# A change to a kernel

A Trainium2 kernel in raw Bass. Each change is traced through the code before it is run; then its result is given, and at the end why.

## The inputs

From the reference program:

~~~python
kernel_name = 'mk_adj_preln_d2_adj_128_8f1b4a'
~~~

The reference program's inputs, by name, type and shape:

~~~text
x: float32 [16, 1024, 128]
adj: float32 [1024, 1024]
L0_gnn_weight: float32 [128, 128]
L0_gnn_bias: float32 [128]
L1_gnn_w3_w: float32 [128, 256]
L1_gnn_w3_b: float32 [128]
L1_gnn_u3_w: float32 [128, 128]
L1_gnn_u3_b: float32 [128]
L1_gnn_w4_w: float32 [128, 256]
L1_gnn_w4_b: float32 [128]
L1_gnn_w5_w: float32 [128, 256]
L1_gnn_w5_b: float32 [128]
L1_gnn_u5_w: float32 [128, 128]
L1_gnn_u5_b: float32 [128]
~~~

## The kernel

This version passes the check below. Lines that stand in the diff are not repeated here, as marked.

~~~python
import concourse.bass as bass
from concourse import mybir
from contextlib import ExitStack
def gnn_kernel(nc, x, adj, w0, b0, w3, b3, u3, c3, w4, b4, w5, b5, u5, c5, out):
    F32 = mybir.dt.float32
    F32R = mybir.dt.float32r
    I32 = mybir.dt.int32
    ACT = mybir.ActivationFunctionType
    ALU = mybir.AluOpType
    BATCHES, NODES, D = x.shape
    P = 128
    BLOCKS = NODES // P
    HALF = NODES // 2
    HB = BLOCKS // 2
    PAIRS = BATCHES // 2
    STEPS = 5
    HRS = 2 + 2 * STEPS
    LAST = HRS - 1
    QS = 2 * STEPS
    EPS = 1e-5
# ... lines 21 to 27 stand in the diff
    ctx = ExitStack()
    with ctx:
        def sb(name, shape, dt=F32):
            return ctx.enter_context(nc.sbuf_tensor(name, shape, dt))
        def two(name, shape, dt=F32):
            return [sb(f"{name}_{s}", shape, dt) for s in range(2)]
        def bank(name):
            return ctx.enter_context(nc.psum_tensor(name, [P, HALF], F32))
        def sem(name):
# ... lines 37 to 46 stand in the diff
        BZ, BR, BV, B0 = range(4)
        bias_in = sb("bias_in", [P, 6])
        bias = sb("bias", [P, 4])
        x_in = two("x_in", [P, BLOCKS, D])
        x1 = two("x1", [P, BLOCKS, D])
        y = two("y", [P, BLOCKS, D])
        nh_hi = two("nh_hi", [P, BLOCKS, D], F32R)
        nh_lo = two("nh_lo", [P, BLOCKS, D], F32R)
        h = two("h", [P, NODES])
        h_hi = two("h_hi", [P, NODES], F32R)
        h_lo = two("h_lo", [P, NODES], F32R)
        z = two("z", [P, NODES])
        stats = two("stats", [P, BLOCKS, 6])
        mean2 = two("mean2", [P, BLOCKS])
        gap = two("gap", [P, BLOCKS])
        rstd = two("rstd", [P, BLOCKS])
        var_eps = two("var_eps", [P, BLOCKS])
        newton = two("newton", [P, BLOCKS])
        shift = two("shift", [P, BLOCKS])
        m_hi = sb("m_hi", [P, NODES], F32R)
        m_lo = sb("m_lo", [P, NODES], F32R)
        hu = sb("hu", [P, NODES])
        rh = sb("rh", [P, NODES])
# ... lines 70 to 82 stand in the diff
        w_hi_done = sem("w_hi_done")
        w_lo_done = sem("w_lo_done")
        bias_done = sem("bias_done")
        adjT_done = sem("adjT_done")
        adj_hi_done = sem("adj_hi_done")
        adj_lo_done = sem("adj_lo_done")
# ... lines 89 to 95 stand in the diff
        v_done = sem("v_done")
        l0_done = sem("l0_done")
        yT_done = sem("yT_done")
        m_hi_done = sem("m_hi_done")
        nh_hi_done = sem("nh_hi_done")
        hu_copied = sem("hu_copied")
        r_ready = sem("r_ready")
        z_ready = sem("z_ready")
        rh_hi_done = sem("rh_hi_done")
        cand_ready = sem("cand_ready")
        h_hi_done = sem("h_hi_done")
        l0_ready = sem("l0_ready")
        y0_ready = sem("y0_ready")
        y_copied = sem("y_copied")
        m_lo_done = sem("m_lo_done")
        nh_lo_done = sem("nh_lo_done")
        r_sum = sem("r_sum")
        z_sum = sem("z_sum")
        rh_done = sem("rh_done")
        rh_lo_done = sem("rh_lo_done")
        diff_done = sem("diff_done")
        zdiff_done = sem("zdiff_done")
        h_ready = sem("h_ready")
        h_lo_done = sem("h_lo_done")
        x1_ready = sem("x1_ready")
        out_ready = sem("out_ready")
        stats_done = sem("stats_done")
        halves_done = sem("halves_done")
        gap_done = sem("gap_done")
        var_done = sem("var_done")
        shift_done = sem("shift_done")
        y1_ready = sem("y1_ready")
        rsqrt_op = sem("rsqrt_op")
        def cols(half):
            return slice(half * HALF, (half + 1) * HALF)
        def blks(half):
            return slice(half * HB, (half + 1) * HB)
# ... lines 133 to 157 stand in the diff
        @block.sync
        def _(sp):
            def load_x(p, slot):
                sp.dma_start(x_in[slot][:, :, :].rearrange("p b d -> p (b d)"),
                             x_dram[bass.ds(2 * p + slot, 1), :, :].rearrange("n p f -> p (n f)")
                             ).then_inc(x_loaded[slot], 16)
            def store(p, slot):
# ... lines 165 to 177 stand in the diff
                for slot in range(2):
                    sp.wait_ge(x1_ready, 2 * (2 * p + slot + 1))
                    load_x(p + 1, slot)
                for slot in range(2):
                    store(p, slot)
            for slot in range(2):
                store(PAIRS - 1, slot)
            for slot in range(2):
                sp.wait_ge(stored[slot], 16 * (PAIRS + 1))
        @block.gpsimd
        def _(pool):
            pool.memset(ident[:, :], 0.0).then_inc(ident_done, 1)
            pool.wait_ge(ident_done, 1)
            pool.affine_select(out=ident[:, :], in_=ident[:, :], compare_op=ALU.not_equal, fill=1.0, base=0,
                               pattern=[[-1, P]], channel_multiplier=1).then_inc(ident_done, 1)
# ... lines 193 to 216 stand in the diff
                        pe.wait_ge(nh_hi_done, 2 * g + k // HB + 1)
                        pe.wait_ge(nh_lo_done, 2 * g + k // HB + 1)
                    for n, (a, b) in enumerate(((nh_hi, adj_hi), (nh_hi, adj_lo), (nh_lo, adj_hi))):
                        last = nc.tensor.matmul(ps_m[half][:, :], a[slot][:, k, :], b[:, k, cols(half)],
                                                start=(k == 0 and n == 0), stop=(k == BLOCKS - 1 and n == 2))
                if blocks[-1] == BLOCKS - 1:
                    last.then_inc(big_done, 1)
            def product(bank_out, w, a_hi, a_lo, half, start=True, stop=True):
                c = cols(half)
# ... lines 226 to 238 stand in the diff
                pe.wait_ge(y1_ready, n + 1)
                for half in range(2):
                    for k in range(HB):
                        last = nc.tensor.transpose(ps_v[half][:, k * P:(k + 1) * P],
                                                   y[slot][:, half * HB + k, :], ident[:, :])
                    last.then_inc(yT_done, 1)
            def finish_candidate(q):
                for half in range(2):
                    pe.wait_ge(rh_hi_done, 2 * q + half + 1)
                    pe.wait_ge(rh_lo_done, 2 * q + half + 1)
# ... lines 249 to 262 stand in the diff
                    transpose_h(other, ps_v)
# ... lines 264 to 269 stand in the diff
                    transpose_h(other, ps_v)
                big(slot, g, 1, range(HB, BLOCKS))
# ... lines 272 to 296 stand in the diff
                for half in range(2):
                    product(ps_u[half], UZR, h_hi[slot], h_lo[slot], half).then_inc(hu_done, 1)
                    pe.wait_ge(m_hi_done, 2 * g + half + 1)
                    pe.wait_ge(m_lo_done, 2 * g + half + 1)
# ... lines 301 to 307 stand in the diff
                if j == 2:
                    pe.wait_ge(y_copied, 2 * n_l0(p, 2))
                elif pending == "step":
                    pe.wait_ge(nh_hi_done, 2 * (g + 2))
                    pe.wait_ge(nh_lo_done, 2 * (g + 2))
                for half in range(2):
                    product(ps_v[half], WV, m_hi, m_lo, half, stop=False)
# ... lines 315 to 343 stand in the diff
                for b in range(HB):
                    last = nc.scalar.activation(y[slot][:, b, :], source[:, b, :], ACT.Identity,
                                                bias=shift[slot][:, b:b + 1], scale=rstd[slot][:, b:b + 1])
                last.then_inc(y0_ready, 1)
                for half, ready in enumerate((y0_ready, y1_ready)):
# ... lines 349 to 354 stand in the diff
            def candidate(q):
                for half in range(2):
# ... lines 357 to 376 stand in the diff
                    normalise(p, 0, 1)
                elif j in (1, 2):
                    normalise(p, 1, other)
                elif not final:
                    normalise(p + 1, 0, 0)
                round_m(g, 1)
                if j in (1, 2):
                    for half in range(2):
# ... lines 385 to 400 stand in the diff
                for half in range(2):
                    act.wait_ge(hu_done, 2 * q + half + 1)
                    nc.scalar.activation(hu[:, cols(half)], ps_u[half][:, :], ACT.Copy).then_inc(hu_copied, 1)
                for half in range(2):
                    c = cols(half)
                    act.wait_ge(r_sum, 2 * q + half + 1)
                    nc.scalar.activation(rh[:, c], rh[:, c], ACT.Sigmoid, bias=bias[:, BR:BR + 1]
                                         ).then_inc(r_ready, 1)
                for half in range(2):
                    c = cols(half)
                    act.wait_ge(rh_done, 2 * q + half + 1)
                    nc.scalar.activation(rh_hi[:, c], rh[:, c], ACT.Copy).then_inc(rh_hi_done, 1)
# ... lines 413 to 443 stand in the diff
                for b in range(BLOCKS):
                    last = nc.vector.bn_stats(stats[slot][:, b, :], source[slot][:, b, :])
                last.then_inc(stats_done, 1)
                dve.wait_ge(stats_done, n + 1)
                st = stats[slot]
                nc.vector.tensor_add(mean2[slot][:, :], st[:, :, 1], st[:, :, 4])
                nc.vector.tensor_sub(gap[slot][:, :], st[:, :, 1], st[:, :, 4])
                nc.vector.tensor_add(var_eps[slot][:, :], st[:, :, 2], st[:, :, 5]).then_inc(halves_done, 1)
                dve.wait_ge(halves_done, n + 1)
                nc.vector.scalar_tensor_tensor(out=gap[slot][:, :], in0=gap[slot][:, :], scalar=0.25,
                                               in1=gap[slot][:, :], op0=ALU.mult, op1=ALU.mult
                                               ).then_inc(gap_done, 1)
                dve.wait_ge(gap_done, n + 1)
                nc.vector.scalar_tensor_tensor(out=var_eps[slot][:, :], in0=var_eps[slot][:, :], scalar=1.0 / D,
                                               in1=gap[slot][:, :], op0=ALU.mult, op1=ALU.add
                                               ).then_inc(var_done, 1)
                dve.wait_ge(var_done, n + 1)
                v, t, r = var_eps[slot], newton[slot], rstd[slot]
                c = RSQRT_OPS * n
                nc.vector.tensor_scalar(v[:, :], v[:, :], EPS, None, ALU.add).then_inc(rsqrt_op, 1)
                dve.wait_ge(rsqrt_op, c + 1)
                nc.vector.tensor_scalar(r[:, :].bitcast(I32), v[:, :].bitcast(I32), -0.5, RSQRT_GUESS,
                                        ALU.mult, ALU.add).then_inc(rsqrt_op, 1)
                for k in range(NEWTON_STEPS):
                    dve.wait_ge(rsqrt_op, c + 3 * k + 2)
                    nc.vector.tensor_mul(t[:, :], r[:, :], r[:, :]).then_inc(rsqrt_op, 1)
                    dve.wait_ge(rsqrt_op, c + 3 * k + 3)
                    nc.vector.scalar_tensor_tensor(out=t[:, :], in0=t[:, :], scalar=-0.5, in1=v[:, :],
                                                   op0=ALU.mult, op1=ALU.mult).then_inc(rsqrt_op, 1)
                    dve.wait_ge(rsqrt_op, c + 3 * k + 4)
                    nc.vector.scalar_tensor_tensor(out=r[:, :], in0=t[:, :], scalar=1.5, in1=r[:, :],
                                                   op0=ALU.add, op1=ALU.mult).then_inc(rsqrt_op, 1)
                dve.wait_ge(rsqrt_op, c + RSQRT_OPS)
                nc.vector.scalar_tensor_tensor(out=shift[slot][:, :], in0=mean2[slot][:, :], scalar=-0.5,
                                               in1=rstd[slot][:, :], op0=ALU.mult, op1=ALU.mult
                                               ).then_inc(shift_done, 1)
                dve.wait_ge(shift_done, n + 1)
                for b in range(HB, BLOCKS):
                    last = nc.vector.tensor_scalar(y[slot][:, b, :], source[slot][:, b, :], r[:, b:b + 1],
                                                   shift[slot][:, b:b + 1], ALU.mult, ALU.add)
                last.then_inc(y1_ready, 1)
            def split_y(g, slot):
                for half in range(2):
                    dve.wait_ge(nh_hi_done, 2 * g + half + 1)
                    nc.vector.scalar_tensor_tensor(out=flat(nh_lo[slot], half), in0=flat(y[slot], half),
                                                   scalar=0.0, in1=flat(nh_hi[slot], half).bitcast(F32),
                                                   op0=ALU.max, op1=ALU.subtract).then_inc(nh_lo_done, 1)
            def rest_m(g, half):
# ... lines 492 to 503 stand in the diff
                    nc.vector.tensor_mul(cand[:, c], cand[:, c], z[slot][:, c]).then_inc(zdiff_done, 1)
                for half in range(2):
# ... lines 506 to 537 stand in the diff
                    for half in range(2):
# ... lines 539 to 553 stand in the diff
                    c = cols(half)
                    dve.wait_ge(hu_copied, 2 * q + half + 1)
# ... lines 556 to 562 stand in the diff
                    nc.vector.tensor_mul(rh[:, c], rh[:, c], h[slot][:, c]).then_inc(rh_done, 1)
                for half in range(2):
                    c = cols(half)
                    dve.wait_ge(rh_hi_done, 2 * q + half + 1)
                    nc.vector.tensor_sub(rh_lo[:, c], rh[:, c], rh_hi[:, c].bitcast(F32)).then_inc(rh_lo_done, 1)
                dve.wait_ge(z_done, 2 * (q + 1))
                for half in range(2):
# ... lines 570 to 581 stand in the diff
    import numpy as _np
    import concourse.bacc as _bacc
    from concourse import mybir as _mybir
    from concourse.bass_utils import run_bass_kernel_spmd as _run
    nc = _bacc.Bacc("TRN2", target_bir_lowering=False, num_devices=1)
    arrays, args = {}, []
    for name in _INS:
        a = _np.ascontiguousarray(inputs[name])
        arrays[f"in_{name}_dram"] = a
        args.append(nc.dram_tensor(f"in_{name}_dram", a.shape, _mybir.dt.from_np(a.dtype), kind="ExternalInput").ap())
    shape = inputs["x"].shape
    args.append(nc.dram_tensor("out_0_dram", shape, _mybir.dt.float32, kind="ExternalOutput").ap())
    gnn_kernel(nc, *args)
    r = _run(nc, [arrays], core_ids=[0])
    return r.results[0]["out_0_dram"]
~~~

## The check

Each version is built for the chip and then run in the instruction-level simulator with its race detector on. The run must end, and the outputs must be finite and agree with the reference within bounds. A version can fail by a data race, a semaphore race, a deadlock, NaN or inf, wrong values, a read of memory that it has not written, or a refusal by the build. The simulator fills memory that was never written with NaN and refuses most reads of bytes that still belong to an earlier tile.

## Change 1, to the kernel above

~~~diff
--- before.py
+++ after.py
@@ -21,7 +21,6 @@
     NEWTON_STEPS = 3
     RSQRT_OPS = 2 + 3 * NEWTON_STEPS
     RSQRT_GUESS = float(0x5F3759DF)
-    RING = 4
     x_dram = x.rearrange("n (p b) d -> n p (b d)", b=BLOCKS)
     out_dram = out.rearrange("n (p b) d -> n p (b d)", b=BLOCKS)
     adj_dram = adj.rearrange("(p b) m -> b p m", b=BLOCKS)
@@ -37,10 +36,9 @@
             return ctx.enter_context(nc.semaphore(name))
         adj_hi = sb("adj_hi", [P, BLOCKS, NODES], F32R)
         adj_lo = sb("adj_lo", [P, BLOCKS, NODES], F32R)
-        adj_in = sb("adj_in", [P, RING, NODES])
+        adj_in = sb("adj_in", [P, BLOCKS, NODES])
         ident = sb("ident", [P, P])
         L0, WZ, WR, WV, UZR, UV = range(6)
-        w_in = sb("w_in", [P, 8, D])
         w_raw = sb("w_raw", [P, 6, D])
         w_hi = sb("w_hi", [P, 6, D], F32R)
         w_lo = sb("w_lo", [P, 6, D], F32R)
@@ -70,13 +68,14 @@
         rh_hi = sb("rh_hi", [P, NODES], F32R)
         rh_lo = sb("rh_lo", [P, NODES], F32R)
         cand = sb("cand", [P, NODES])
+        w_in = cand[:, 0:6 * D].rearrange("p (k d) -> p k d", d=D)
         ps_m = [bank("ps_m0"), bank("ps_m1")]
         ps_v = [bank("ps_v0"), bank("ps_v1")]
         ps_u = [bank("ps_u0"), bank("ps_u1")]
         ps_r = [bank("ps_r0"), bank("ps_r1")]
-        ps_adj = ps_r + ps_v
+        ps_adj = ps_r + ps_v + ps_u
         weights_in = sem("weights_in")
-        adj_in_done = [sem(f"adj_in_done{k}") for k in range(RING)]
+        adj_in_done = [sem(f"adj_in_done{k}") for k in range(BLOCKS)]
         ident_done = sem("ident_done")
         w_sum = sem("w_sum")
         wT_done = sem("wT_done")
@@ -89,7 +88,9 @@
         x_loaded = [sem(f"x_loaded{s}") for s in range(2)]
         stored = [sem(f"stored{s}") for s in range(2)]
         big_done = sem("big_done")
-        h_done = sem("hT_done")
+        h_done = sem("h_done")
+        h0_end_done = sem("h0_end_done")
+        h1_end_done = sem("h1_end_done")
         hu_done = sem("hu_done")
         r_done = sem("r_done")
         z_done = sem("z_done")
@@ -133,25 +134,34 @@
         def flat(t, half):
             return t[:, blks(half), :].rearrange("p b d -> p (b d)")
         def pair_schedule(eng, half_round):
-            def rest_of_pair(p):
-                for j in (1, 2, 3):
-                    half_round(p, j, 0)
+            def layer0(p):
+                half_round(p, 0, 0)
+                half_round(p, 1, 0)
+            def layer1(p):
+                half_round(p, 2, 0)
+                half_round(p, 3, 0)
                 with eng.Fori(0, STEPS - 2) as i:
                     half_round(p, 4, i)
                     half_round(p, 5, i)
                 half_round(p, LAST - 1, 0)
                 half_round(p, LAST, 0)
-            half_round(0, 0, 0)
+            layer0(0)
             with eng.Fori(0, PAIRS - 1) as p:
-                rest_of_pair(p)
-                half_round(p + 1, 0, 0)
-            rest_of_pair(PAIRS - 1)
+                layer1(p)
+                layer0(p + 1)
+            layer1(PAIRS - 1)
+        def before_all(p):
+            return type(p) is int and p == 0
+        def after_all(p):
+            return type(p) is int and p == PAIRS - 1
         def n_all(p, j, i):
             return HRS * p + (j + 2 * i)
         def n_steps(p, j, i):
             return QS * p + (max(j - 2, 0) + 2 * i)
         def n_l0(p, j):
             return 2 * p + min(j, 2)
+        def n_turned(p, j, i):
+            return (HRS - 2) * p + (j - 1 + 2 * i)
         def n_norms(p, layer, slot):
             return 4 * p + 2 * layer + slot
         block = ctx.enter_context(nc.Block())
@@ -165,13 +175,17 @@
                 sp.wait_ge(out_ready, 2 * (2 * p + slot + 1))
                 sp.dma_start(out_dram[bass.ds(2 * p + slot, 1), :, :].rearrange("n p f -> p (n f)"),
                              x1[slot][:, :, :].rearrange("p b d -> p (b d)")).then_inc(stored[slot], 16)
+            load_x(0, 0)
             for b in range(BLOCKS):
-                if b >= RING:
-                    sp.wait_ge(adjT_done, 2 * (b - RING + 1))
-                sp.dma_start(adj_in[:, b % RING, :], adj_dram[b, :, :]).then_inc(adj_in_done[b % RING], 16)
-                if b == RING - 1:
-                    load_x(0, 0)
-                    load_x(0, 1)
+                sp.dma_start(adj_in[:, b, :], adj_dram[b, :, :]).then_inc(adj_in_done[b], 16)
+            load_x(0, 1)
+            for n, w in enumerate((w3, w4, w5)):
+                sp.dma_start(w_in[:, 2 * n:2 * n + 2, :], w.rearrange("o (a c) -> o a c", a=2)
+                             ).then_inc(weights_in, 16)
+            for k, w in ((UZR, u3), (UV, u5), (L0, w0)):
+                sp.dma_start(w_raw[:, k, :], w).then_inc(weights_in, 16)
+            for n, v in enumerate((b3, c3, b4, b5, c5, b0)):
+                sp.dma_start(bias_in[:, n:n + 1], v.rearrange("(d a) -> d a", a=1)).then_inc(weights_in, 16)
             for slot in range(2):
                 sp.sem_inc(stored[slot], 16)
             with sp.Fori(0, PAIRS - 1) as p:
@@ -193,24 +207,28 @@
         @block.tensor
         def _(pe):
             pe.wait_ge(ident_done, 2)
-            for b in range(BLOCKS):
-                pe.wait_ge(adj_in_done[b % RING], 16 * (b // RING + 1))
-                source = adj_in[:, b % RING, :].rearrange("p (q k) -> p k q", k=BLOCKS)
-                for half in range(2):
-                    if b >= 2:
-                        pe.wait_ge(adj_hi_done, 2 * (b - 2) + half + 1)
-                        pe.wait_ge(adj_lo_done, 2 * (b - 2) + half + 1)
+            def transpose_adj(b):
+                pe.wait_ge(adj_in_done[b], 16)
+                source = adj_in[:, b, :].rearrange("p (q k) -> p k q", k=BLOCKS)
+                for half in range(2):
+                    if b >= 3:
+                        pe.wait_ge(adj_hi_done, 2 * (b - 3) + half + 1)
+                        pe.wait_ge(adj_lo_done, 2 * (b - 3) + half + 1)
                     for k in range(HB):
-                        last = nc.tensor.transpose(ps_adj[2 * (b % 2) + half][:, k * P:(k + 1) * P],
+                        last = nc.tensor.transpose(ps_adj[2 * (b % 3) + half][:, k * P:(k + 1) * P],
                                                    source[:, half * HB + k, :], ident[:, :])
                     last.then_inc(adjT_done, 1)
-            pe.wait_ge(w_sum, 1)
-            for k in range(1, 6):
-                last = nc.tensor.transpose(ps_u[k // 5][:, (k - 1) % 4 * D:((k - 1) % 4 + 1) * D],
-                                           w_raw[:, k, :], ident[:, :])
-            last.then_inc(wT_done, 1)
-            pe.wait_ge(adj_hi_done, 2 * BLOCKS)
-            pe.wait_ge(adj_lo_done, 2 * BLOCKS)
+            def transpose_weights():
+                pe.wait_ge(w_sum, 1)
+                pe.wait_ge(adj_lo_done, 2 * BLOCKS)
+                for k in range(1, 6):
+                    last = nc.tensor.transpose(ps_u[k // 5][:, (k - 1) % 4 * D:((k - 1) % 4 + 1) * D],
+                                               w_raw[:, k, :], ident[:, :])
+                last.then_inc(wT_done, 1)
+            for b in range(BLOCKS - 2):
+                transpose_adj(b)
+            pe.wait_ge(adj_hi_done, BLOCKS)
+            pe.wait_ge(adj_lo_done, BLOCKS)
             def big(slot, g, half, blocks):
                 for k in blocks:
                     if half == 0 and k % HB == 0:
@@ -226,13 +244,13 @@
                 nc.tensor.matmul(bank_out[:, :], w_hi[:, w, :], a_hi[:, c], start=start, stop=False)
                 nc.tensor.matmul(bank_out[:, :], w_hi[:, w, :], a_lo[:, c], start=False, stop=False)
                 return nc.tensor.matmul(bank_out[:, :], w_lo[:, w, :], a_hi[:, c], start=False, stop=stop)
-            def transpose_h(slot, banks):
+            def transpose_h(slot, banks, done=h_done):
                 for half in range(2):
                     for k in range(HB):
                         c = (half * HB + k) * P
                         last = nc.tensor.transpose(banks[half][:, k * P:(k + 1) * P], h[slot][:, c:c + P],
                                                    ident[:, :])
-                    last.then_inc(h_done, 1)
+                    last.then_inc(done, 1)
             def transpose_y(p, slot):
                 n = n_norms(p, 1, slot)
                 pe.wait_ge(y0_ready, n + 1)
@@ -249,14 +267,16 @@
                     product(ps_v[half], UV, rh_hi, rh_lo, half, start=False).then_inc(v_done, 1)
             def half_round(p, j, i):
                 slot, g, q = j % 2, n_all(p, j, i), n_steps(p, j, i)
-                first = type(p) is int and p == 0 and j == 0
+                first = before_all(p) and j == 0
                 other = 1 - slot
                 pending = "none" if first else "layer 0" if j in (1, 2) else "last step" if j in (0, LAST) else "step"
                 cut = 2 if pending == "layer 0" else HB
                 if pending == "last step" and j == 0:
                     pe.wait_ge(out_ready, 4 * p - 2)
                 big(slot, g, 0, range(cut))
-                if pending == "layer 0":
+                if first:
+                    transpose_adj(BLOCKS - 2)
+                elif pending == "layer 0":
                     pe.wait_ge(l0_ready, 2 * n_l0(p, j))
                     if j == 2:
                         pe.wait_ge(y_copied, 2 * n_l0(p, 1))
@@ -264,6 +284,10 @@
                 elif pending != "none":
                     finish_candidate(q - 1)
                 big(slot, g, 0, range(cut, BLOCKS))
+                if first:
+                    transpose_adj(BLOCKS - 1)
+                    transpose_weights()
+                    pe.wait_ge(adj_hi_done, 2 * BLOCKS)
                 big(slot, g, 1, range(HB))
                 if pending == "step":
                     pe.wait_ge(h_ready, 2 * q)
@@ -272,25 +296,27 @@
                 if pending == "layer 0":
                     transpose_y(p, other)
                 if j < 2:
-                    if pending == "last step":
-                        pe.wait_ge(h_ready, 2 * q)
-                        transpose_h(other, ps_v)
                     if j == 1:
                         pe.wait_ge(l0_ready, 2 * n_l0(p, 1))
-                    elif not first:
+                    elif first:
+                        pe.wait_ge(w_hi_done, 2)
+                        pe.wait_ge(w_lo_done, 2)
+                    else:
                         pe.wait_ge(z_sum, q)
+                    if j == 1 and not before_all(p):
+                        pe.wait_ge(h_ready, 2 * q)
                         pe.wait_ge(r_sum, 2 * q)
+                        transpose_h(slot, ps_r, h1_end_done)
                     for half in range(2):
                         pe.wait_ge(m_hi_done, 2 * g + half + 1)
                         pe.wait_ge(m_lo_done, 2 * g + half + 1)
                         product(ps_u[half], L0, m_hi, m_lo, half).then_inc(l0_done, 1)
-                    if pending == "last step":
-                        pe.wait_ge(out_ready, 4 * p)
                     return
                 pe.wait_ge(h_hi_done, q + 1)
                 pe.wait_ge(h_lo_done, q + 1)
                 if j == 2:
                     pe.wait_ge(l0_ready, 2 * n_l0(p, 2))
+                    pe.wait_ge(stored[1], 16 * (p + 1))
                 else:
                     pe.wait_ge(z_sum, q)
                     pe.wait_ge(r_sum, 2 * q)
@@ -301,7 +327,7 @@
                     product(ps_r[half], WR, m_hi, m_lo, half).then_inc(r_done, 1)
                 if pending == "last step":
                     pe.wait_ge(h_ready, 2 * q)
-                    transpose_h(other, ps_m)
+                    transpose_h(other, ps_m, h0_end_done)
                 for half in range(2):
                     pe.wait_ge(hu_copied, 2 * q + half + 1)
                     product(ps_u[half], WZ, m_hi, m_lo, half).then_inc(z_done, 1)
@@ -315,29 +341,23 @@
             pair_schedule(pe, half_round)
             finish_candidate(QS * PAIRS - 1)
             pe.wait_ge(h_ready, 2 * QS * PAIRS)
-            transpose_h(1, ps_v)
+            transpose_h(1, ps_v, h1_end_done)
         @block.scalar
         def _(act):
-            for n, w in enumerate((w3, w4, w5)):
-                act.dma_start(w_in[:, 2 * n:2 * n + 2, :], w.rearrange("o (a c) -> o a c", a=2)
-                              ).then_inc(weights_in, 16)
-            act.dma_start(w_raw[:, UZR, :], u3).then_inc(weights_in, 16)
-            act.dma_start(w_raw[:, UV, :], u5).then_inc(weights_in, 16)
-            act.dma_start(w_raw[:, L0, :], w0).then_inc(weights_in, 16)
-            for n, v in enumerate((b3, c3, b4, b5, c5, b0)):
-                act.dma_start(bias_in[:, n:n + 1], v.rearrange("(d a) -> d a", a=1)).then_inc(weights_in, 16)
-            for b in range(BLOCKS):
+            nc.scalar.preload_act_table(ACT.Sigmoid)
+            def round_adj(b):
                 for half in range(2):
                     act.wait_ge(adjT_done, 2 * b + half + 1)
                     nc.scalar.activation(adj_hi[:, blks(half), b * P:(b + 1) * P],
-                                         ps_adj[2 * (b % 2) + half][:, :].rearrange("p (k q) -> p k q", q=P),
+                                         ps_adj[2 * (b % 3) + half][:, :].rearrange("p (k q) -> p k q", q=P),
                                          ACT.Copy).then_inc(adj_hi_done, 1)
-            act.wait_ge(weights_in, 12 * 16)
-            nc.scalar.activation(w_hi[:, L0, :], w_raw[:, L0, :], ACT.Copy).then_inc(w_hi_done, 1)
-            act.wait_ge(wT_done, 1)
-            nc.scalar.activation(w_hi[:, 1:5, :].rearrange("p k d -> p (k d)"), ps_u[0][:, :], ACT.Copy)
-            nc.scalar.activation(w_hi[:, 5, :], ps_u[1][:, 0:D], ACT.Copy).then_inc(w_hi_done, 1)
-            act.wait_ge(bias_done, 1)
+            def round_weights():
+                act.wait_ge(weights_in, 12 * 16)
+                nc.scalar.activation(w_hi[:, L0, :], w_raw[:, L0, :], ACT.Copy).then_inc(w_hi_done, 1)
+                act.wait_ge(wT_done, 1)
+                nc.scalar.activation(w_hi[:, 1:5, :].rearrange("p k d -> p (k d)"), ps_u[0][:, :], ACT.Copy)
+                nc.scalar.activation(w_hi[:, 5, :], ps_u[1][:, 0:D], ACT.Copy).then_inc(w_hi_done, 1)
+                act.wait_ge(bias_done, 1)
             def normalise(p, layer, slot):
                 source, n = (x_in, x1)[layer][slot], n_norms(p, layer, slot)
                 act.wait_ge(shift_done, n + 1)
@@ -349,6 +369,10 @@
                     act.wait_ge(ready, n + 1)
                     nc.scalar.activation(flat(nh_hi[slot], half), flat(y[slot], half), ACT.Relu
                                          ).then_inc(nh_hi_done, 1)
+            def round_first_h(p, j):
+                act.wait_ge(y_copied, 2 * n_l0(p, j))
+                nc.scalar.activation(h_hi[j - 1][:, :], h[j - 1][:, :], ACT.Copy
+                                     ).then_inc(h_hi_done, 1)
             def round_m(g, half):
                 act.wait_ge(big_done, 2 * g + half + 1)
                 nc.scalar.activation(m_hi[:, cols(half)], ps_m[half][:, :], ACT.Copy).then_inc(m_hi_done, 1)
@@ -357,20 +381,25 @@
                     act.wait_ge(v_done, 2 * q + half + 1)
                     nc.scalar.activation(cand[:, cols(half)], ps_v[half][:, :], ACT.Tanh,
                                          bias=bias[:, BV:BV + 1]).then_inc(cand_ready, 1)
+            round_adj(0)
             normalise(0, 0, 0)
+            for b in range(1, BLOCKS - 1):
+                round_adj(b)
             def half_round(p, j, i):
                 slot, g, q = j % 2, n_all(p, j, i), n_steps(p, j, i)
-                first = type(p) is int and p == 0 and j == 0
-                final = type(p) is int and p == PAIRS - 1
+                first, final = before_all(p) and j == 0, after_all(p)
                 other = 1 - slot
                 if j > 2 or (j == 0 and not first):
                     candidate(q - 1)
                 round_m(g, 0)
+                if first:
+                    round_adj(BLOCKS - 1)
+                    round_weights()
                 if 3 <= j < LAST:
                     act.wait_ge(h_ready, 2 * q)
                     nc.scalar.activation(h_hi[other][:, :], h[other][:, :], ACT.Copy).then_inc(h_hi_done, 1)
                     for half in range(2):
-                        act.wait_ge(h_done, 2 * (g - 1) + half + 1)
+                        act.wait_ge(h_done, 2 * n_turned(p, j, i) + half + 1)
                         nc.scalar.activation(flat(nh_hi[other], half), ps_v[half][:, :], ACT.Copy
                                              ).then_inc(nh_hi_done, 1)
                 elif j == 0:
@@ -385,16 +414,16 @@
                         act.wait_ge(yT_done, 2 * n_l0(p, other) + half + 1)
                         nc.scalar.activation(h[other][:, cols(half)], ps_v[half][:, :], ACT.Relu
                                              ).then_inc(y_copied, 1)
-                    act.wait_ge(y_copied, 2 * n_l0(p, j))
-                    nc.scalar.activation(h_hi[other][:, :], h[other][:, :], ACT.Copy).then_inc(h_hi_done, 1)
                 if j < 2:
                     for half in range(2):
                         act.wait_ge(l0_done, 2 * n_l0(p, j) + half + 1)
                         nc.scalar.activation(h[slot][:, cols(half)], ps_u[half][:, :], ACT.Identity,
                                              bias=bias[:, B0:B0 + 1]).then_inc(l0_ready, 1)
-                    if j == 0 and not first:
-                        act.wait_ge(z_sum, q)
-                        act.wait_ge(h_ready, 2 * q)
+                    if j == 1:
+                        round_first_h(p, j)
+                        if not before_all(p):
+                            act.wait_ge(z_sum, q)
+                            act.wait_ge(h_ready, 2 * q)
                     return
                 if j > 2:
                     act.wait_ge(z_sum, q)
@@ -413,31 +442,35 @@
                 act.wait_ge(z_sum, q + 1)
                 nc.scalar.activation(z[slot][:, :], z[slot][:, :], ACT.Sigmoid, bias=bias[:, BZ:BZ + 1]
                                      ).then_inc(z_ready, 1)
+                if j == 2:
+                    round_first_h(p, j)
             pair_schedule(act, half_round)
             candidate(QS * PAIRS - 1)
         @block.vector
         def _(dve):
-            dve.wait_ge(weights_in, 12 * 16)
-            nc.vector.tensor_add(w_raw[:, WZ:WV + 1, :], w_in[:, 0:6:2, :], w_in[:, 1:6:2, :]
-                                 ).then_inc(w_sum, 1)
-            nc.vector.tensor_add(bias[:, BZ:BZ + 1], bias_in[:, 0:1], bias_in[:, 1:2])
-            nc.vector.tensor_add(bias[:, BR:BR + 1], bias_in[:, 2:3], bias_in[:, 1:2])
-            nc.vector.tensor_add(bias[:, BV:BV + 1], bias_in[:, 3:4], bias_in[:, 4:5])
-            nc.vector.tensor_copy(bias[:, B0:B0 + 1], bias_in[:, 5:6]).then_inc(bias_done, 1)
-            for b in range(BLOCKS):
+            def rest_adj(b):
                 for half in range(2):
                     dve.wait_ge(adj_hi_done, 2 * b + half + 1)
                     part = (slice(None), blks(half), slice(b * P, (b + 1) * P))
-                    nc.vector.tensor_sub(adj_lo[part], ps_adj[2 * (b % 2) + half][:, :].rearrange("p (k q) -> p k q", q=P),
-                                         adj_hi[part].bitcast(F32)).then_inc(adj_lo_done, 1)
-            dve.wait_ge(w_hi_done, 1)
-            nc.vector.tensor_sub(w_lo[:, L0, :], w_raw[:, L0, :], w_hi[:, L0, :].bitcast(F32)
-                                 ).then_inc(w_lo_done, 1)
-            dve.wait_ge(w_hi_done, 2)
-            nc.vector.tensor_sub(w_lo[:, 1:5, :].rearrange("p k d -> p (k d)"), ps_u[0][:, :],
-                                 w_hi[:, 1:5, :].rearrange("p k d -> p (k d)").bitcast(F32))
-            nc.vector.tensor_sub(w_lo[:, 5, :], ps_u[1][:, 0:D], w_hi[:, 5, :].bitcast(F32)
-                                 ).then_inc(w_lo_done, 1)
+                    nc.vector.tensor_sub(adj_lo[part], ps_adj[2 * (b % 3) + half][:, :].rearrange(
+                        "p (k q) -> p k q", q=P), adj_hi[part].bitcast(F32)).then_inc(adj_lo_done, 1)
+            def sum_weights():
+                dve.wait_ge(weights_in, 12 * 16)
+                nc.vector.tensor_add(w_raw[:, WZ:WV + 1, :], w_in[:, 0:6:2, :], w_in[:, 1:6:2, :]
+                                     ).then_inc(w_sum, 1)
+                nc.vector.tensor_add(bias[:, BZ:BZ + 1], bias_in[:, 0:1], bias_in[:, 1:2])
+                nc.vector.tensor_add(bias[:, BR:BR + 1], bias_in[:, 2:3], bias_in[:, 1:2])
+                nc.vector.tensor_add(bias[:, BV:BV + 1], bias_in[:, 3:4], bias_in[:, 4:5])
+                nc.vector.tensor_copy(bias[:, B0:B0 + 1], bias_in[:, 5:6]).then_inc(bias_done, 1)
+            def rest_weights():
+                dve.wait_ge(w_hi_done, 1)
+                nc.vector.tensor_sub(w_lo[:, L0, :], w_raw[:, L0, :], w_hi[:, L0, :].bitcast(F32)
+                                     ).then_inc(w_lo_done, 1)
+                dve.wait_ge(w_hi_done, 2)
+                nc.vector.tensor_sub(w_lo[:, 1:5, :].rearrange("p k d -> p (k d)"), ps_u[0][:, :],
+                                     w_hi[:, 1:5, :].rearrange("p k d -> p (k d)").bitcast(F32))
+                nc.vector.tensor_sub(w_lo[:, 5, :], ps_u[1][:, 0:D], w_hi[:, 5, :].bitcast(F32)
+                                     ).then_inc(w_lo_done, 1)
             def layernorm(p, layer, slot):
                 n = n_norms(p, layer, slot)
                 source = x_in if layer == 0 else x1
@@ -492,12 +525,13 @@
                 dve.wait_ge(m_hi_done, 2 * g + half + 1)
                 nc.vector.tensor_sub(m_lo[:, cols(half)], ps_m[half][:, :], m_hi[:, cols(half)].bitcast(F32)
                                      ).then_inc(m_lo_done, 1)
-            def new_state(slot, q):
-                dve.wait_ge(z_ready, q + 1)
+            def new_state_begin(slot, q):
                 for half in range(2):
                     c = cols(half)
                     dve.wait_ge(cand_ready, 2 * q + half + 1)
                     nc.vector.tensor_sub(cand[:, c], cand[:, c], h[slot][:, c]).then_inc(diff_done, 1)
+            def new_state_end(slot, q):
+                dve.wait_ge(z_ready, q + 1)
                 for half in range(2):
                     c = cols(half)
                     dve.wait_ge(diff_done, 2 * q + half + 1)
@@ -506,32 +540,57 @@
                     c = cols(half)
                     dve.wait_ge(zdiff_done, 2 * q + half + 1)
                     nc.vector.tensor_add(h[slot][:, c], h[slot][:, c], cand[:, c]).then_inc(h_ready, 1)
-            def output(slot, g, banks):
-                for half in range(2):
-                    dve.wait_ge(h_done, 2 * g + half + 1)
+            def rest_first_h(p, j):
+                dve.wait_ge(h_hi_done, QS * p + j)
+                nc.vector.tensor_sub(h_lo[j - 1][:, :], h[j - 1][:, :], h_hi[j - 1][:, :].bitcast(F32)
+                                     ).then_inc(h_lo_done, 1)
+            def output(p, slot, banks):
+                for half in range(2):
+                    dve.wait_ge((h0_end_done, h1_end_done)[slot], 2 * p + half + 1)
                     nc.vector.tensor_add(flat(x1[slot], half), flat(x1[slot], half), banks[half][:, :]
                                          ).then_inc(out_ready, 1)
-            for slot in range(2):
-                dve.wait_ge(x_loaded[slot], 16)
-                layernorm(0, 0, slot)
+            dve.wait_ge(x_loaded[0], 16)
+            layernorm(0, 0, 0)
+            for b in range(HB):
+                rest_adj(b)
             split_y(0, 0)
+            sum_weights()
+            for b in range(HB, BLOCKS - 1):
+                rest_adj(b)
             def half_round(p, j, i):
                 slot, g, q = j % 2, n_all(p, j, i), n_steps(p, j, i)
                 other = 1 - slot
-                first = type(p) is int and p == 0 and j == 0
-                final = type(p) is int and p == PAIRS - 1
+                first, final = before_all(p) and j == 0, after_all(p)
                 if j in (1, 2):
+                    if j == 1 and not before_all(p):
+                        new_state_end(1, q - 1)
                     dve.wait_ge(stored[other], 16 * (p + 1))
                     for half in range(2):
-                        dve.wait_ge(h_done, 2 * (g - 1) + half + 1)
+                        dve.wait_ge(h_done, 2 * n_turned(p, j, i) + half + 1)
                         nc.vector.tensor_add(flat(x1[other], half), flat(x_in[other], half), ps_v[half][:, :]
                                              ).then_inc(x1_ready, 1)
                     dve.wait_ge(x1_ready, 2 * n_l0(p, j))
                     layernorm(p, 1, other)
-                elif not first:
-                    new_state(other, q - 1)
-                rest_m(g, 0)
-                if 3 <= j < LAST:
+                    rest_m(g, 0)
+                    split_y(g + 1, other)
+                    rest_m(g, 1)
+                elif first:
+                    rest_m(g, 0)
+                    rest_adj(BLOCKS - 1)
+                    rest_weights()
+                    dve.wait_ge(x_loaded[1], 16)
+                    layernorm(0, 0, 1)
+                    split_y(g + 1, 1)
+                    rest_m(g, 1)
+                elif j == 0:
+                    rest_m(g, 0)
+                    new_state_begin(1, q - 1)
+                    split_y(g + 1, 1)
+                    rest_m(g, 1)
+                elif j < LAST:
+                    new_state_begin(other, q - 1)
+                    new_state_end(other, q - 1)
+                    rest_m(g, 0)
                     dve.wait_ge(h_hi_done, q + 2)
                     nc.vector.tensor_sub(h_lo[other][:, :], h[other][:, :], h_hi[other][:, :].bitcast(F32)
                                          ).then_inc(h_lo_done, 1)
@@ -539,15 +598,18 @@
                         dve.wait_ge(nh_hi_done, 2 * (g + 1) + half + 1)
                         nc.vector.tensor_sub(flat(nh_lo[other], half), ps_v[half][:, :],
                                              flat(nh_hi[other], half).bitcast(F32)).then_inc(nh_lo_done, 1)
-                elif not (final and j == LAST):
-                    split_y(g + 1, other)
-                rest_m(g, 1)
-                if j in (1, 2):
-                    dve.wait_ge(h_hi_done, q + j)
-                    nc.vector.tensor_sub(h_lo[other][:, :], h[other][:, :], h_hi[other][:, :].bitcast(F32)
-                                         ).then_inc(h_lo_done, 1)
-                if j == 0 and not first:
-                    output(1, g - 1, ps_v)
+                    rest_m(g, 1)
+                else:
+                    rest_m(g, 0)
+                    new_state_begin(other, q - 1)
+                    new_state_end(other, q - 1)
+                    rest_m(g, 1)
+                    if not final:
+                        split_y(g + 1, other)
+                if j == 1:
+                    if not before_all(p):
+                        output(p - 1, 1, ps_r)
+                    rest_first_h(p, j)
                 if j < 2:
                     return
                 for half in range(2):
@@ -556,7 +618,7 @@
                     dve.wait_ge(r_done, 2 * q + half + 1)
                     nc.vector.tensor_add(rh[:, c], ps_r[half][:, :], hu[:, c]).then_inc(r_sum, 1)
                 if j == LAST:
-                    output(0, g - 1, ps_m)
+                    output(p, 0, ps_m)
                 for half in range(2):
                     c = cols(half)
                     dve.wait_ge(r_ready, 2 * q + half + 1)
@@ -570,12 +632,15 @@
                     c = cols(half)
                     last = nc.vector.tensor_add(z[slot][:, c], ps_u[half][:, :], hu[:, c])
                 last.then_inc(z_sum, 1)
+                if j == 2:
+                    rest_first_h(p, j)
                 if j in (LAST - 1, LAST) and not final:
                     dve.wait_ge(x_loaded[slot], 16 * (p + 2))
                     layernorm(p + 1, 0, slot)
             pair_schedule(dve, half_round)
-            new_state(1, QS * PAIRS - 1)
-            output(1, HRS * PAIRS - 1, ps_v)
+            new_state_begin(1, QS * PAIRS - 1)
+            new_state_end(1, QS * PAIRS - 1)
+            output(PAIRS - 1, 1, ps_v)
 _INS = ["x", "adj", "L0_gnn_weight", "L0_gnn_bias", "L1_gnn_w3_w", "L1_gnn_w3_b", "L1_gnn_u3_w", "L1_gnn_u3_b",
         "L1_gnn_w4_w", "L1_gnn_w4_b", "L1_gnn_w5_w", "L1_gnn_w5_b", "L1_gnn_u5_w", "L1_gnn_u5_b"]
 def kernel(**inputs):
~~~

### Trace

**Step 1. The hunks in order.**
- Setup constants: `RING` goes; `adj_in` gets `BLOCKS` slots and one semaphore each.
- `w_in` becomes a view of `cand[:, 0:6*D]`; `ps_adj` gains `ps_u`, six banks.
- `h_done` is split: `h0_end_done` and `h1_end_done` count the end-state transposes.
- Schedule: `layer0` (j=0,1), `layer1` (j=2..11); new `before_all`, `after_all`, `n_turned`.
- SP: all weight DMAs move here, with `x_in[1]` after adj.
- PE: transposes of adj 6, 7 and the weights move into the first half round; slot 1's end transpose moves to j=1 and `ps_r`.
- ACT: table preload, `round_adj`, `round_weights`, `round_first_h` later.
- DVE: split setup; `new_state` in two parts; slot 1 output moves to j=1; j=11 is reordered.

**Step 2. Shapes and space.** `w_hi[:, 1:5, :]` flattened matches `ps_u[0][:, :]`, so HALF = 4D. With D=128, NODES=1024, BLOCKS=8, HB=4. Bytes per partition:
- adj_hi, adj_lo, adj_in: 98304.
- ident 512; w_raw, w_hi, w_lo 9216; biases 40.
- Nine `two` tensors: 73728.
- stats 384, six small pairs 384.
- m_hi, m_lo, hu, rh, rh_hi, rh_lo, cand: 28672.

The sum is 211240. The Trainium skill's SBUF page gives 224 KiB less 16 KiB of DMA scratch, about 208 KiB. That leaves about 1,600 bytes; padding the two bias tensors to 32 bytes costs 24. It fits, narrowly. Eight PSUM banks are unchanged.

**Step 3. `w_in` inside `cand`.** 6·128 = 768 ≤ 1024 columns. `sum_weights` reads it after `weights_in` ≥ 192; the DMAs number 3+3+6 = 12, so 192 is the total. The first other write of `cand` is ACT's tanh after `v_done`. PE reaches `v_done` only after `w_sum`, so DVE's read is ordered before it.

**Step 4. adj transposes.** Banks by b%3: 0 `ps_r`, 1 `ps_v`, 2 `ps_u`. b=3 waits hi/lo ≥ 1, 2 (b=0 drained); b=5 waits 5, 6; b=6 waits 7, 8; b=7 waits 9, 10. The bank indices agree in PE, ACT and DVE.
Does `big` half 0 start too early? It reads `adj_hi[:, k, cols(0)]`, columns 0..511, which are written by b=0..3. PE waits for `adj_hi_done` and `adj_lo_done` ≥ 8, exactly b≤3. Half 1 starts after `adj_lo_done` ≥ 16 and `adj_hi_done` ≥ 16. The transposes between parts of half 0 go to other banks, so the `ps_m[0]` accumulation bits stand.

**Step 5. Setup deadlock?** ACT: adj 0, normalise, adj 1..6, `round_m(0,0)`, adj 7, weights. DVE: layernorm, adj 0..3, `split_y`, sums, adj 4..6, `rest_m(0,0)`, adj 7, weights. PE: b=0..5, wait 8, big half 0 first part (nh from ACT and DVE already in line), b=6, the rest of half 0 (`big_done` 1), b=7, weights. ACT's adj 6 needs b=6, which follows only work that is ready. `round_m(0,0)` needs `big_done` 1, which comes before PE needs adj_lo 16. `transpose_weights` waits 16, so `ps_u` from b=5 is drained. The L0 products wait `w_hi_done` 2 and `w_lo_done` 2, after both readers of `ps_u`. DVE then does `layernorm(0,0,1)` for ACT's `normalise(0,0,1)`; the order of n stays 0,1,2,3. No cycle.

**Step 6. `h_done` counts.** Increments now come at j=1..10 only, ten transposes of two. `n_turned` = 10p + (j−1+2i): p=0, j=1 gives waits 1, 2; p=0, j=2 gives 3, 4; j=10 gives 19, 20; p=1, j=1 gives 21, 22. `h0_end_done` advances at each j=11 and `output(p,0)` waits 2p+half+1. `h1_end_done` first advances at pair 1, j=1, and `output(p-1,1)` waits 1, 2 there. The last one uses `ps_v` and 2(PAIRS−1)+half+1. All match.

**Step 7. Split `new_state`.** At j=0, q=10p: DVE subtracts h[1] from cand, with `cand_ready` waited. At j=1 the end part waits `z_ready` q, then `diff_done` and `zdiff_done`. Can h[1], z[1] or cand change between? ACT's j=0 writes h[0]; h[1] is written only after j=1's `l0_done`. cand is next written at j=3, after ACT's j=1 wait `h_ready` 2q. z[1] is next written at j=3. Closed.

**Step 8. h[1] end state versus layer 0's result.** PE at j=1: `h_ready` 2q, `r_sum` 2q, `transpose_h(slot, ps_r, h1_end_done)`, then the L0 products with `l0_done`. The Trainium skill's TensorE page says matmuls complete in program order, so `l0_done` shows h[1] was read before ACT overwrites it. `r_sum` 2q covers the old readers of `ps_r`.
Does the j=2 WR product overwrite `ps_r` before `output` reads it? PE waits `h_lo_done` q+1, which DVE gives in `rest_first_h`, after `output`; `stored[1]` ≥ 16(p+1) also implies `out_ready` 4p. At p=0 the initial `sem_inc` supplies 16.

**Step 9. Removed waits.** `out_ready` 4p guarded `ps_v` at j=1; slot 1 no longer uses `ps_v` there, and the tanh read is covered by `l0_ready` 2(2p+1). `r_sum` at j=0 moved to the `ps_r` write. `z_sum` q remains for `ps_u`. `ps_m` at j=0 still waits `out_ready` 4p−2, slot 0's output of pair p−1, because the increment order remains slot 0 then slot 1.

**Step 10. j=1 cycle?** DVE's first needs (`z_ready` from j=11, `stored[0]` 16(p+1) from a store needing only `out_ready` 4p−2, `h_done` from PE) are met. It then runs layernorm, `rest_m` 0, `split_y`, `rest_m` 1. PE's products need those `m_lo_done`, and `output` comes after them. ACT's `round_first_h` follows `l0_ready`, and DVE's `rest_first_h` comes last. At j=2 DVE waits `stored[1]`, whose store needs `out_ready` 4p from j=1. No cycle.

**Step 11. First h halves.** `h_hi_done` order: 10p+1 at j=1, 10p+2 at the end of j=2, 10p+3 at j=3; DVE waits QS·p+j, then q+2 = 10p+3. PE j=2 waits 10p+1 and j=3 waits 10p+2. At the end of j=2 both ACT and DVE have passed `z_sum`, so neither holds the other.

**Step 12. j=11 on DVE.** `rest_m(g,0)`, both state parts, `rest_m(g,1)`, `split_y`. ACT issues candidate, `round_m` 0, normalise, `round_m` 1, none of which waits on `split_y`. PE needs the split only at the next j=0. The order is sound; h[0] goes to `ps_m` after both `m_lo_done` waits.

**Step 13. Weighing.** `preload_act_table` is a builder call whose body is not shown, and SBUF has under 2 KiB spare. The riskiest new access is the end transpose of h[1] into `ps_r`, closed by `pe.wait_ge(r_sum, 2 * q)` before it and `h_lo_done` after it. No fault was met, so the version should pass.

Verdict before the run: it passes the check (chance of passing: 87 in 100).

### Result

The version passed the check.

## Why change 1 passed

A near version deadlocked:

~~~text
DeadlockException: Deadlock detected!
simulate(): machine quiescent with 29 timeline(s) still parked — deadlock:
  core 0 I-2192: parked on SemWait { wait: SyncWait { sync_type: semaphore, id: 159, ant_name: Some("shift_done"), wait_mode: sem_ge_imm, wait_value: Some(2), wait_reg: None }, receive_overhead_ns: 8 }
  core 0 I-301: parked on SemWait { wait: SyncWait { sync_type: semaphore, id: 132, ant_name: Some("m_hi_done"), wait_mode: sem_ge_imm, wait_value: Some(2), wait_reg: None }, receive_overhead_ns: 12 }
[cut]
~~~

From that version to this one:

~~~diff
--- before.py
+++ after.py
@@ -579,8 +579,8 @@
                     rest_adj(BLOCKS - 1)
                     rest_weights()
-                    rest_m(g, 1)
                     dve.wait_ge(x_loaded[1], 16)
                     layernorm(0, 0, 1)
                     split_y(g + 1, 1)
+                    rest_m(g, 1)
                 elif j == 0:
                     rest_m(g, 0)
~~~

The place most likely to break was vector's new first half round, because `layernorm(0, 0, 1)` no longer runs in setup. On scalar, the first half round issues `normalise(p, 0, 1)` before `round_m(g, 1)`. The former waits `shift_done` ≥ n + 1 = 2, and only the latter brings `m_hi_done` to 2. Vector's `rest_m(g, 1)` waits `m_hi_done` ≥ 2·0 + 1 + 1 = 2, and only its `layernorm(0, 0, 1)` brings `shift_done` to 2.

The passing code puts `layernorm(0, 0, 1)` and `split_y(g + 1, 1)` first and `rest_m(g, 1)` last, so the norm statistics need nothing from `round_m(g, 1)`.

The near version put `rest_m(g, 1)` ahead of the layernorm. Each engine then waited for an increment standing behind the other's wait. The message shows both values: I-2192 on `shift_done` 2, which is scalar's `normalise`, and I-301 on `m_hi_done` 2. The message names no engine. I-301 is likely vector's `rest_m` or tensor's layer 0 product, which waits for the same value. Either way vector is held there.

The deciding rule comes from the code: one engine's waits run in issue order, so an increment behind a wait cannot satisfy a wait ahead of it.

The trace in hindsight. Step 5 decided it, by lining up the three engines through setup and placing `layernorm(0,0,1)` ahead of scalar's `normalise(0,0,1)`. It stopped short of `rest_m(g, 1)`, so it never compared the `m_hi_done` 2 wait with the `shift_done` 2 wait, the pair that hung in the near version; "No cycle" was true but not fully shown. Step 13 named the `ps_r` transpose as the riskiest access instead. The SBUF sum recounts to 211240 bytes, about 1,600 under about 212,800. The pass settles the two doubts of step 13, that the build takes `preload_act_table` and that the space suffices. A run on a chip is not run.

To carry over. When setup work on one engine is moved into a loop's first pass, write out both engines' order there and check that every increment the other awaits stands before any wait that the other satisfies only later.
